# A change to a kernel

A Trainium2 kernel in Tile for eight cores. Each change is traced through the code before it is run; then its result is given, and at the end why.

## The inputs

From the reference program:

~~~python
kernel_name = 'mk_xattn_seq_d1_seqx_r4_71cd49'
_drawn_inputs = setup_float32
def setup_float32(seed: int=0):
    np.random.seed(seed)
    _w = jnp.asarray
    def _rec_inputs():
        import jax
        import jax.numpy as jnp
        _rk = jax.random.key(0)
        x = -0.000125 + 0.9999 * jax.random.normal(jax.random.fold_in(_rk, 1), (16, 112, 512), jnp.float32)
        _lenS = 112 - jax.random.randint(jax.random.fold_in(_rk, 7), (16,), 0, max(1, 112 // 4) + 1, jnp.int32)
        _lenS2 = 375 - jax.random.randint(jax.random.fold_in(_rk, 8), (16,), 0, max(1, 375 // 4) + 1, jnp.int32)
        _ctx_1024P = jax.random.normal(jax.random.fold_in(_rk, 11), (16, 16, 256), jnp.float32)
        _ctx_1024c = jax.random.dirichlet(jax.random.fold_in(_rk, 511), 0.3 * jnp.ones((16,), jnp.float32), (16, 375))
        _ctx_1024t = jnp.einsum('bsk,bkd->bsd', _ctx_1024c, _ctx_1024P)
        _ctx_1024t = _ctx_1024t * jax.lax.rsqrt(jnp.mean(jnp.square(_ctx_1024t)) + 1e-12) * 0.953939
        ctx_1024 = 4.13588e-05 + 0.999923 * (_ctx_1024t + 0.3 * jax.random.normal(jax.random.fold_in(_rk, 611), (16, 375, 256), jnp.float32))
        return (x, ctx_1024)
    x, ctx_1024 = _rec_inputs()
    def _L0_xattn_setup():
        import jax, jax.numpy as jnp
        import numpy as np
        EPS = 1e-06
        def _rmsnorm(x, w):
            var = jnp.mean(jnp.square(x), axis=-1, keepdims=True)
            return x * jax.lax.rsqrt(var + EPS) * w
        key = jax.random.key(0)
        ks = jax.random.split(key, 6)
        B, N, M = (4, 1024, 512)
        d_model, memory_dim = (512, 256)
        hidden_states = jax.random.normal(ks[0], (B, N, d_model), dtype=jnp.float32)
        memory = jax.random.normal(ks[1], (B, M, memory_dim), dtype=jnp.float32)
        W_mem = jax.random.normal(ks[2], (d_model, memory_dim), dtype=jnp.float32) / np.sqrt(memory_dim)
        W_gate = jax.random.normal(ks[3], (d_model, 2 * d_model), dtype=jnp.float32) / np.sqrt(2 * d_model)
        b_gate = jax.random.normal(ks[4], (d_model,), dtype=jnp.float32) * 0.01
        norm_w = jnp.ones((d_model,), dtype=jnp.float32)
        return {'hidden_states': hidden_states, 'memory': memory, 'W_mem': W_mem, 'W_gate': W_gate, 'b_gate': b_gate, 'norm_w': norm_w}
    _L0_xattn_all = _L0_xattn_setup()
    _L0_xattn_in = {k: v for k, v in _L0_xattn_all.items() if k in ('W_mem', 'W_gate', 'b_gate', 'norm_w')}
    del _L0_xattn_all
    return {'x': x, 'ctx_1024': ctx_1024, 'L0_xattn_W_mem': _L0_xattn_in['W_mem'], 'L0_xattn_W_gate': _L0_xattn_in['W_gate'], 'L0_xattn_b_gate': _L0_xattn_in['b_gate'], 'L0_xattn_norm_w': _L0_xattn_in['norm_w']}
def setup_float32(seed=0):
    import zlib
    import numpy as np
    out = dict(_drawn_inputs(seed))
    spreads = {'L0_xattn_norm_w': (1.0, 0.2)}
    factors = {'L0_xattn_b_gate': 50.776}
    for name, (base, spread) in spreads.items():
        noise = np.random.default_rng([zlib.crc32(name.encode()), seed]).standard_normal(out[name].shape)
        drawn = base * np.exp(spread * noise) if base else spread * noise
        out[name] = jnp.asarray(drawn.astype(out[name].dtype))
    for name, factor in factors.items():
        out[name] = (out[name] * factor).astype(out[name].dtype)
    return out
def setup_inputs():
    return {k: jnp.asarray(v).astype(jnp.bfloat16) for k, v in setup_float32(0).items()}
~~~

## The kernel

This version passes the check below.

~~~python
from concourse import mybir
from concourse.libnrt import (
    CoreAddress,
    get_dma_mask_from_physical,
    logical_to_physical_core_id,
)
AF = mybir.ActivationFunctionType
ALU = mybir.AluOpType
AX = mybir.AxisListType
BF = mybir.dt.bfloat16
F32 = mybir.dt.float32
I32 = mybir.dt.int32
SP = mybir.EngineType.SP
POOL = mybir.EngineType.Pool
PE = mybir.EngineType.PE
ACT = mybir.EngineType.Activation
DVE = mybir.EngineType.DVE
NB = 2
N = 112
D = 512
E = 256
M = 375
MP = 125
MT = 3
EPS = 1e-6
FS = D // 8
def input_shard_spec():
    axes = ("core_a", "core_b", "hbm")
    return {
        "x": (axes, None, None),
        "ctx_1024": (axes, None, None),
        "L0_xattn_W_gate": (axes, None),
    }
def kernel(tc, ins, outs):
    nc = tc.nc
    x, mem = ins["x"], ins["ctx_1024"]
    w, wg = ins["L0_xattn_W_mem"], ins["L0_xattn_W_gate"]
    bg, nw = ins["L0_xattn_b_gate"], ins["L0_xattn_norm_w"]
    out = outs[0]
    groups = [list(range(8))]
    with tc.sbuf_pool(name="sb", bufs=1) as sb, tc.psum_pool(name="ps", bufs=1) as ps:
        xn = [sb.tile([N, D], BF, name=f"xn{b}") for b in range(NB)]
        wn = [sb.tile([128, 2, E], BF, name=f"wn{i}") for i in range(2)]
        mn = [sb.tile([MP, MT, E], BF, name=f"mn{b}") for b in range(NB)]
        wgs = sb.tile([FS, 2 * D], BF, name="wgs")
        bgb = sb.tile([N, D], BF, name="bgb")
        nwb = sb.tile([N, D], BF, name="nwb")
        ident = sb.tile([128, 128], BF, name="ident")
        zer = sb.tile([128, D], BF, name="zer")
        epst = sb.tile([128, 1], F32, name="epst")
        mhalf = sb.tile([N, 1], F32, name="mhalf")
        junk = sb.tile([128, 1], F32, name="junk")
        nc.vector.memset(zer[:], 0.0)
        mv = mem.rearrange("b (p t) e -> p b t e", t=MT)
        wv = w.rearrange("(k p) e -> p k e", p=128)
        nc.sync.dma_start(out=xn[0][:], in_=x[0])
        nc.sync.dma_start(out=mn[0][:], in_=mv[:, 0])
        nc.sync.dma_start(out=wn[0][:], in_=wv[:, 0:2])
        nc.sync.dma_start(out=wn[1][:], in_=wv[:, 2:4])
        nc.sync.dma_start(out=wgs[:], in_=wg[:, :])
        nc.sync.dma_start(
            out=bgb[:], in_=bg.rearrange("(o f) -> o f", o=1).broadcast_to([N, D])
        )
        nc.sync.dma_start(out=xn[1][:], in_=x[1])
        nc.sync.dma_start(out=mn[1][:], in_=mv[:, 1])
        nc.sync.dma_start(
            out=nwb[:], in_=nw.rearrange("(o f) -> o f", o=1).broadcast_to([N, D])
        )
        nc.gpsimd.memset(ident[:], 1.0)
        nc.gpsimd.affine_select(
            out=ident[:], in_=ident[:], pattern=[[-1, 128]],
            compare_op=ALU.is_equal, fill=0.0, base=0, channel_multiplier=1,
        )
        nc.vector.memset(epst[:], EPS)
        nc.gpsimd.memset(mhalf[:], -0.5)
        recv = sb.tile([N, 7, NB, D], BF, name="recv")
        mine = [sb.tile([N, D], BF, name=f"mine{b}") for b in range(NB)]
        xT = [sb.tile([128, 4, N], BF, name=f"xT{b}") for b in range(NB)]
        qT = [sb.tile([128, 2, N], BF, name=f"qT{b}") for b in range(NB)]
        mT = [sb.tile([128, 2, M], BF, name=f"mT{b}") for b in range(NB)]
        wT = sb.tile([128, 2, D], BF, name="wT")
        w2T = sb.tile([128, 4, FS], BF, name="w2T")
        part1 = [sb.tile([128, 2, FS], BF, name=f"part1{i}") for i in range(2)]
        partg = sb.tile([128, 2, FS], BF, name="partg")
        full1 = [sb.tile([128, 8, 2, FS], BF, name=f"full1{i}") for i in range(2)]
        fullg = sb.tile([128, 8, 2, FS], BF, name="fullg")
        PT = [sb.tile([MP, MT, N], BF, name=f"PT{b}") for b in range(NB)]
        PTl = sb.tile([MP, N], BF, name="PTl")
        cT = [sb.tile([128, 2, N], BF, name=f"cT{b}") for b in range(NB)]
        def tp():
            return ps.tile([128, 1024], BF, name="tp", tag="tp", bufs=3)
        def mm(shape, name):
            return ps.tile(shape, F32, name=name, tag="mm", bufs=2)
        H = D // 2
        halves = (slice(0, H), slice(H, D))
        g0 = [ps.tile([N, D], F32, name=f"gt0{h}") for h in range(2)]
        g1 = ps.tile([N, D], F32, name="gt1")
        gt = (
            ((halves[0], g0[0][:, 0:H]), (halves[1], g0[1][:, 0:H])),
            ((halves[0], g1[:, 0:H]), (halves[1], g0[0][:, 0:H])),
        )
        def warm(b, n=D):
            nc.tensor.matmul(
                (g0[0], g1, g0[1])[b][:, 0:n], lhsT=zer[:, 0:N], rhs=zer[:, 0:n], start=True, stop=False,
                skip_group_check=True,
            )
        def x_tr(b):
            pt = tp()
            for k in range(4):
                nc.tensor.transpose(
                    pt[:, k * N : (k + 1) * N], xn[b][:, k * 128 : (k + 1) * 128],
                    ident[0:N, 0:N],
                )
            src = pt[:, 0 : 4 * N].rearrange("p (k n) -> p k n", k=4)
            if b == 0:
                for ks in (slice(0, 2), slice(2, 4)):
                    nc.vector.tensor_copy(out=xT[b][:, ks], in_=src[:, ks])
            else:
                nc.vector.tensor_copy(out=xT[b][:], in_=src)
        def q_mm(b):
            qp = (
                mm([128, 2, N], "qp") if b == 0
                else ps.tile([128, 2, N], F32, name="qq", tag="tp", bufs=3)
            )
            for i in range(2):
                for et in range(2):
                    for j in range(2):
                        k = 2 * i + j
                        nc.tensor.matmul(
                            qp[:, et, :], lhsT=wn[i][:, j, et * 128 : (et + 1) * 128],
                            rhs=xT[b][:, k], start=(k == 0 and et == 0),
                            stop=(k == 3 and et == 1), skip_group_check=True,
                        )
            if b == 0:
                nc.vector.tensor_scalar_mul(qT[b][:], qp[:], float(D) ** -0.5)
            else:
                nc.scalar.mul(qT[b][:], qp[:], float(D) ** -0.5)
        def m_tr(b):
            for ets in ((0,), (1,)) if b == 0 else ((0, 1),):
                pt = tp()
                for et in ets:
                    for t in range(MT):
                        nc.tensor.transpose(
                            pt[:, et * 384 + t * 128 : et * 384 + t * 128 + MP],
                            mn[b][:, t, et * 128 : (et + 1) * 128], ident[0:MP, 0:MP],
                        )
                lo, hi = ets[0], ets[-1] + 1
                dst = mT[b][:, lo:hi].rearrange("p e (t m) -> p e t m", t=MT)
                src = pt[:, 0:768].rearrange("p (e t m) -> p e t m", e=2, t=MT)
                yield lambda: nc.vector.tensor_copy(
                    out=dst, in_=src[:, lo:hi, :, 0:MP]
                )
        def w_tr(et):
            pt = tp()
            for k in range(4):
                nc.tensor.transpose(
                    pt[:, k * 128 : (k + 1) * 128],
                    wn[k // 2][:, k % 2, et * 128 : (et + 1) * 128], ident[:],
                )
            return lambda: nc.scalar.mul(wT[:, et, :], pt[:, 0:D], 0.5)
        def wg_tr():
            pt = tp()
            for c in range(8):
                nc.tensor.transpose(
                    pt[:, c * FS : (c + 1) * FS], wgs[:, c * 128 : (c + 1) * 128],
                    ident[0:FS, 0:FS],
                )
            src = pt[:, 0 : 8 * FS].rearrange("p (c f) -> p c f", c=8)
            for i in range(2):
                nc.scalar.copy(part1[i][:], src[:, 2 * i : 2 * i + 2])
            nc.scalar.copy(w2T[:], src[:, 4:8])
        def g_mm():
            gp = mm([128, 2, FS], "gp")
            for et in range(2):
                for k in range(4):
                    nc.tensor.matmul(
                        gp[:, et, :], lhsT=wn[k // 2][:, k % 2, et * 128 : (et + 1) * 128],
                        rhs=w2T[:, k, :], start=(k == 0), stop=(k == 3),
                    )
            nc.scalar.copy(partg[:], gp[:])
        sps, dgs, Ps = {}, {}, {}
        def s_mm(b):
            sps[b] = mm([N, M], "sp")
            for et in range(2):
                nc.tensor.matmul(
                    sps[b][:], lhsT=qT[b][:, et, :], rhs=mT[b][:, et, :],
                    start=(et == 0), stop=(et == 1),
                )
        nmx = [sb.tile([N, 1], F32, name=f"nmx{b}") for b in range(NB)]
        rs = [sb.tile([N, 1], F32, name=f"rs{b}") for b in range(NB)]
        ssum = [sb.tile([N, 1], F32, name=f"ssum{b}") for b in range(NB)]
        def smax(b):
            nc.vector.reduce_max(nmx[b][:], sps[b][:], axis=AX.X, negate=True)
        def sexp(b):
            Ps[b] = sb.tile([N, M], BF, name=f"P{b}")
            nc.scalar.activation(
                Ps[b][:], sps[b][:], AF.Exp, bias=nmx[b][:], scale=1.0,
                accum_out=ssum[b][:],
            )
        def sdiag(b):
            nc.vector.reciprocal(rs[b][:], ssum[b][:])
            dgs[b] = sb.tile([N, N], BF, name=f"dg{b}")
            nc.vector.tensor_scalar_mul(dgs[b][:], ident[0:N, 0:N], rs[b][:])
        def pt_of(b, t):
            return PTl[:] if (b, t) == (0, 2) else PT[b][:, t, :]
        def p_tr(b):
            pp = mm([MP, MT, N], "pp")
            last = ps.tile([MP, N], F32, name="pl", tag="tp", bufs=3) if b == 0 else None
            for t in range(MT):
                nc.tensor.matmul(
                    last[:] if (b, t) == (0, 2) else pp[:, t, :],
                    lhsT=Ps[b][:, t * MP : (t + 1) * MP], rhs=dgs[b][:],
                    start=True, stop=True,
                )
            if b == 0:
                nc.vector.tensor_copy(out=PT[b][:, 0:2], in_=pp[:, 0:2])
                nc.scalar.copy(PTl[:], last[:])
            else:
                nc.scalar.copy(PT[b][:], pp[:])
        def c_mm(b):
            for et in range(2):
                cp = (
                    mm([128, N], "cp") if et == 0
                    else ps.tile([128, N], F32, name="cq", tag="tp", bufs=3)
                )
                for t in range(MT):
                    nc.tensor.matmul(
                        cp[:], lhsT=mn[b][:, t, et * 128 : (et + 1) * 128],
                        rhs=pt_of(b, t), start=(t == 0), stop=(t == MT - 1),
                    )
                nc.scalar.copy(cT[b][:, et, :], cp[:])
        def bias(b, i=0):
            c, g = gt[b][i]
            if b != i:
                nc.vector.tensor_copy(out=g, in_=bgb[:, c])
            else:
                nc.scalar.copy(g, bgb[:, c])
        def gx_mm(b, ks=range(4), sel=(0, 1)):
            for k in ks:
                for c, g in (gt[b][i] for i in sel):
                    nc.tensor.matmul(
                        g, lhsT=xT[b][:, k, :],
                        rhs=full1[k // 2][:, c.start // FS : c.stop // FS, k % 2, :],
                        start=False, stop=False, skip_group_check=True,
                    )
        cxs = ([], [])
        def gate_mm(b, i):
            c, g = gt[b][i]
            for et in range(2):
                nc.tensor.matmul(
                    g, lhsT=cT[b][:, et, :],
                    rhs=fullg[:, c.start // FS : c.stop // FS, et, :],
                    start=False, stop=(et == 1), skip_group_check=True,
                )
        def cx_mm(b, i):
            cx = ps.tile([N, D], F32, name=f"cx{b}", tag="tp", bufs=3)[:, 0:H]
            cxs[b].append(cx)
            for et in range(2):
                nc.tensor.matmul(
                    cx, lhsT=cT[b][:, et, :], rhs=wT[:, et, halves[i]],
                    start=(et == 0), stop=(et == 1),
                )
        th = [sb.tile([N, D], BF, name=f"th{b}") for b in range(NB)]
        gc = [sb.tile([N, D], BF, name=f"gc{b}") for b in range(NB)]
        fu = [sb.tile([N, D], BF, name=f"fu{b}") for b in range(NB)]
        fw = [sb.tile([N, D], BF, name=f"fw{b}") for b in range(NB)]
        sq = [sb.tile([N, D], BF, name=f"sq{b}") for b in range(NB)]
        def tanh(b, i):
            nc.scalar.activation(th[b][:, halves[i]], gt[b][i][1], AF.Tanh, scale=0.5)
        def mix(b, i):
            h = halves[i]
            nc.vector.scalar_tensor_tensor(
                gc[b][:, h], th[b][:, h], 1.0, cxs[b][i], op0=ALU.add, op1=ALU.mult
            )
        def addx(b, i):
            h = halves[i]
            nc.vector.tensor_add(fu[b][:, h], gc[b][:, h], xn[b][:, h])
        ms = sb.tile([N, 1], F32, name="ms")
        rr0 = sb.tile([N, 1], F32, name="rr0")
        def norm_pool():
            nc.vector.tensor_tensor_reduce(
                sq[0][:], fu[0][:], fu[0][:], 1.0 / D, EPS, ALU.mult, ALU.add, ms[:],
            )
            nc.gpsimd.tensor_tensor(rr0[:], ms[:], mhalf[:], op=ALU.pow)
            nc.vector.tensor_mul(fw[0][:], fu[0][:], nwb[:])
        def last0():
            nc.vector.tensor_scalar_mul(mine[0][:], fw[0][:], rr0[:])
        def norm_act(b):
            ss = [sb.tile([N, 1], F32, name=f"ss{b}{i}") for i in range(2)]
            nc.scalar.activation(
                sq[b][:, halves[0]], fu[b][:, halves[0]], AF.Square,
                scale=float(D) ** -0.5, accum_out=ss[0][:],
            )
            nc.vector.tensor_tensor_reduce(
                sq[b][:, halves[1]], fu[b][:, halves[1]], fu[b][:, halves[1]],
                1.0 / D, EPS, ALU.mult, ALU.add, ss[1][:],
            )
            nc.vector.tensor_mul(fw[b][:], fu[b][:], nwb[:])
            rr = sb.tile([N, 1], F32, name=f"rr{b}")
            nc.scalar.activation(
                rr[:], ss[1][:], AF.Abs_reciprocal_sqrt, scale=1.0, bias=ss[0][:]
            )
            nc.vector.tensor_scalar_mul(mine[b][:], fw[b][:], rr[:])
        with tc.manual_schedule(engines={PE, ACT, DVE}):
            nc.scalar.activation(junk[:], epst[:], AF.Exp)
            for i in range(4):
                warm(i % 3)
            x_tr(0)
            warm(0, 256)
            for ev in m_tr(0):
                ev()
            q_mm(0)
            bias(0, 0)
            bias(0, 1)
            wg_tr()
            s_mm(0)
            smax(0)
            w_tr(0)()
            x_tr(1)
            (ev_m1,) = m_tr(1)
            sexp(0)
            ev_m1()
            g_mm()
            pieces = ((full1[0], part1[0]), (full1[1], part1[1]), (fullg, partg))
            with tc.collective(
                replica_groups=groups, shared_outs=[p[0][:] for p in pieces], sems=3
            ) as cg:
                for i, (dst, src) in enumerate(pieces):
                    cg.remote_dma_broadcast_einops(
                        dst[:].rearrange("p r c f -> p r (c f)"),
                        src[:].rearrange("p c f -> p (c f)"),
                        remote_sem=cg.sems[i], repeat="R p f -> S p R f",
                    )
                for i, (dst, src) in enumerate(pieces):
                    cg.wait_inc(cg.sems[i], 16, acquire=[dst[:]])
            q_mm(1)
            gx_mm(0, (0,))
            sdiag(0)
            ev_w1 = w_tr(1)
            p_tr(0)
            ev_w1()
            s_mm(1)
            smax(1)
            gx_mm(0, (1,))
            c_mm(0)
            bias(1, 0)
            sexp(1)
            gx_mm(0, (2, 3))
            gate_mm(0, 0)
            cx_mm(0, 0)
            gate_mm(0, 1)
            cx_mm(0, 1)
            tanh(0, 0)
            tanh(0, 1)
            sdiag(1)
            bias(1, 1)
            p_tr(1)
            gx_mm(1, sel=(0,))
            gx_mm(1, (0,), sel=(1,))
            c_mm(1)
            gx_mm(1, (1, 2, 3), sel=(1,))
            for i in range(2):
                gate_mm(1, i)
                cx_mm(1, i)
            for i in range(2):
                mix(0, i)
            for i in range(2):
                addx(0, i)
            for i in range(2):
                tanh(1, i)
            nc.scalar.activation(junk[:], epst[:], AF.Abs_reciprocal_sqrt)
            norm_pool()
            last0()
            for i in range(2):
                mix(1, i)
            for i in range(2):
                addx(1, i)
            norm_act(1)
        parts = (
            (range(1, 2), range(2, 5, 2), range(5, 7), range(3, 4), range(7, 8)),
            (range(1, 2), range(2, 5, 2), range(5, 7), range(3, 4), range(7, 8)),
        )
        base = (0, len(parts[0]))
        with tc.collective(
            replica_groups=groups, shared_outs=[recv[:]], sems=sum(map(len, parts))
        ) as cc:
            ov = out.rearrange("(r b) n d -> n r b d", b=NB)
            for arm in tc.SwitchCoreId([POOL, SP], n=128):
                rank = arm.logical % 8
                root = arm.logical - rank
                rp = logical_to_physical_core_id(root)
                addr = CoreAddress.from_physical(rp)
                def mask_of(r):
                    return get_dma_mask_from_physical(
                        logical_to_physical_core_id(root + r), rp
                    )
                if rank == 0:
                    cc.wait_entry_barrier(synchronizes=[recv[:]])
                    nc.sync.dma_start(out=ov[:, 0, 0], in_=mine[0][:])
                    for b in range(NB):
                        for g, part in enumerate(parts[b]):
                            rows = slice(part.start, part.stop, part.step)
                            slots = slice(part.start - 1, part.stop - 1, part.step)
                            if b == 0 and 7 in part:
                                nc.sync.dma_start(out=ov[:, 0, 1], in_=mine[1][:])
                            inc = sum(mask_of(r).bit_count() for r in part)
                            cc.wait_inc(
                                cc.sems[base[b] + g], inc,
                                acquire=[recv[:, slots, b, :]],
                            )
                            nc.sync.dma_start(
                                out=ov[:, rows, b], in_=recv[:, slots, b, :]
                            )
                else:
                    for b in range(NB):
                        g = [rank in part for part in parts[b]].index(True)
                        cc.remote_dma(
                            recv[:, rank - 1, b, :], mine[b][:],
                            remote_sem=cc.sems[base[b] + g],
                            pid=addr.pnc, routing_id=addr.rid,
                            dma_engine_mask=mask_of(rank),
                        )
~~~

## The check

Each version is built for the chip and then run in the instruction-level simulator with its race detector on. The run must end, and the outputs must be finite and agree with the reference within bounds. A version can fail by a data race, a semaphore race, a deadlock, NaN or inf, wrong values, a read of memory that it has not written, or a refusal by the build. The simulator fills memory that was never written with NaN and refuses most reads of bytes that still belong to an earlier tile. Tile gives a tile its slot at its first write; tiles of one tag take their slots in the order in which the code first writes them, while other ready work may be reordered; a deadlock over slots is found when the kernel is built. The race detector takes semaphore waits and drains, with what follows from them, as order. Queue order serves between TensorE's matmuls and transposes, except in the row-tile case below; on another engine it does not order a compute instruction's write after an earlier compute instruction's read, whatever the distance. It also counts as data races, when nothing orders them, two engines on one PSUM bank and 32-partition quadrant, reads included; two matmuls from different row tiles of one tiling mode into one bank and quadrant; and two Pool instructions in which different Q7 cores both read or both write the same 16 partitions, the cores being counted from each operand's start partition. A wait on an engine's compute instruction covers its earlier compute instructions. Most reads of SBUF or PSUM bytes last written under another tensor's name are refused, padding included.

## Change 1, to the kernel above

~~~diff
--- before.py
+++ after.py
@@ -1,3 +1,4 @@
+import struct
 from concourse import mybir
 from concourse.libnrt import (
     CoreAddress,
@@ -24,6 +25,10 @@
 MT = 3
 EPS = 1e-6
 FS = D // 8
+XC = 4
+def bf16_floor(v):
+    bits = struct.unpack("<I", struct.pack("<f", v))[0] & 0xFFFF0000
+    return struct.unpack("<f", struct.pack("<I", bits))[0]
 def input_shard_spec():
     axes = ("core_a", "core_b", "hbm")
     return {
@@ -262,7 +267,13 @@
                 )
         th = [sb.tile([N, D], BF, name=f"th{b}") for b in range(NB)]
         gc = [sb.tile([N, D], BF, name=f"gc{b}") for b in range(NB)]
-        fu = [sb.tile([N, D], BF, name=f"fu{b}") for b in range(NB)]
+        fx = [sb.tile([N, XC + D], BF, name=f"fu{b}") for b in range(NB)]
+        fu = [t[:, XC:] for t in fx]
+        rest = EPS * D
+        for i in range(XC):
+            col = bf16_floor(rest**0.5)
+            nc.gpsimd.memset(fx[0][:, i : i + 1], col)
+            rest = max(rest - col * col, 0.0)
         fw = [sb.tile([N, D], BF, name=f"fw{b}") for b in range(NB)]
         sq = [sb.tile([N, D], BF, name=f"sq{b}") for b in range(NB)]
         def tanh(b, i):
@@ -276,13 +287,21 @@
             h = halves[i]
             nc.vector.tensor_add(fu[b][:, h], gc[b][:, h], xn[b][:, h])
         ms = sb.tile([N, 1], F32, name="ms")
+        junkw = sb.tile([N, XC + H], BF, name="junkw")
         rr0 = sb.tile([N, 1], F32, name="rr0")
+        ss00 = sb.tile([N, 1], F32, name="ss00")
+        def square0():
+            nc.scalar.activation(
+                junkw[:], fx[0][:, 0 : XC + H], AF.Square,
+                scale=float(D) ** -0.5, accum_out=ss00[:],
+            )
         def norm_pool():
             nc.vector.tensor_tensor_reduce(
-                sq[0][:], fu[0][:], fu[0][:], 1.0 / D, EPS, ALU.mult, ALU.add, ms[:],
+                sq[0][:, halves[1]], fu[0][:, halves[1]], fu[0][:, halves[1]],
+                1.0 / D, ss00[:], ALU.mult, ALU.add, ms[:],
             )
             nc.gpsimd.tensor_tensor(rr0[:], ms[:], mhalf[:], op=ALU.pow)
-            nc.vector.tensor_mul(fw[0][:], fu[0][:], nwb[:])
+            nc.vector.tensor_mul(fw[0][:], fu[0], nwb[:])
         def last0():
             nc.vector.tensor_scalar_mul(mine[0][:], fw[0][:], rr0[:])
         def norm_act(b):
@@ -295,7 +314,7 @@
                 sq[b][:, halves[1]], fu[b][:, halves[1]], fu[b][:, halves[1]],
                 1.0 / D, EPS, ALU.mult, ALU.add, ss[1][:],
             )
-            nc.vector.tensor_mul(fw[b][:], fu[b][:], nwb[:])
+            nc.vector.tensor_mul(fw[b][:], fu[b], nwb[:])
             rr = sb.tile([N, 1], F32, name=f"rr{b}")
             nc.scalar.activation(
                 rr[:], ss[1][:], AF.Abs_reciprocal_sqrt, scale=1.0, bias=ss[0][:]
@@ -355,6 +374,11 @@
             sdiag(1)
             bias(1, 1)
             p_tr(1)
+            mix(0, 0)
+            addx(0, 0)
+            square0()
+            mix(0, 1)
+            addx(0, 1)
             gx_mm(1, sel=(0,))
             gx_mm(1, (0,), sel=(1,))
             c_mm(1)
@@ -362,10 +386,6 @@
             for i in range(2):
                 gate_mm(1, i)
                 cx_mm(1, i)
-            for i in range(2):
-                mix(0, i)
-            for i in range(2):
-                addx(0, i)
             for i in range(2):
                 tanh(1, i)
             nc.scalar.activation(junk[:], epst[:], AF.Abs_reciprocal_sqrt)
~~~

### Trace

1. The diff, in order.
   - `import struct`, `XC = 4` and `bf16_floor` are host arithmetic.
   - `fx[b]` replaces `fu[b]`: [112, 516] bf16 under the name `fu{b}`, with `fu[b] = t[:, XC:]` as a view. Four Pool memsets fill columns 0..3 of `fx[0]`.
   - New SBUF tiles are `junkw` [112, 260] bf16 and `ss00` [112, 1] F32. New `square0` is an ACT Square with an accumulator output.
   - `norm_pool` reduces only the second half, with `ss00[:]` in the place of `EPS`.
   - Two `tensor_mul` calls take `fu[0]` and `fu[b]` without `[:]`.
   - `mix(0, i)` and `addx(0, i)` move up to just after `p_tr(1)`, with `square0()` after `addx(0, 0)`. The old loops go.
   - No semaphore or PSUM tile is added.

2. Padding constants. `rest = EPS * D` = 5.12e-4, whose root is about 0.022627. In that binade (2^-6 to 2^-5) the bf16 step is 2^-13, about 0.000122. The ratio 0.022627/0.00012207 is about 185.4, so the floor is 185 steps, 0.022583. Its square is about 5.1000e-4, and `rest` falls to about 2.0e-6. The second trip takes a root near 0.0014 and leaves at most about 1.6% of that. The third and fourth shrink it again, and `max(..., 0.0)` keeps the root real. If `rest` reached 0, `bf16_floor(0.0)` packs to 0. Each column is already a bf16 value, so the memset loses nothing. Square with `scale=float(D) ** -0.5` sums col²/512 over the four columns, which gives EPS to far better than the check needs.

3. Does `square0` count EPS once and the first half once? It reads `fx[0][:, 0 : XC + H]`, columns 0..259. Columns 0..3 are constants; columns 4..259 are `fu[0][:, 0:256]`, because the view starts at 4. Then `norm_pool` multiplies `fu[0][:, halves[1]]`, columns 260..515, scales by 1/512, and starts from `ss00`. The result in `ms` is mean square plus EPS, as before. The start value in that argument was not multiplied by 1/D in the old call, since `EPS` stood there unscaled; `ss00` is already scaled by 1/D. The totals agree.

4. Who writes the bytes first? Columns 0..3 of `fx[0]` come from the four memsets, which are written before `square0` in the code and are under the same tile. Columns 4..259 come from `addx(0, 0)`, directly before `square0()`. Columns 260..515 come from `addx(0, 1)`, before `norm_pool`. For b = 1, columns 0..3 of `fx[1]` are never written; are they ever read? `norm_act(1)` reads only `fu[1]`, `fu[1][:, halves[0]]` and `fu[1][:, halves[1]]`, all at column 4 or later. No unwritten byte is read. `sq[0]` is now only half written and has no reader.

5. Operands. The memset on Pool writes SBUF, [112, 1] bf16 at byte offsets 0, 2, 4 and 6, aligned to the element. All four start at partition 0, so each Q7 core keeps its own 16 partitions in each, and the bytes are distinct. `fu` begins 8 bytes into the row, which suits bf16. All inputs start at partition 0, so no vector instruction mixes quadrants. The accumulator output is F32. `fu[0]` is already an access pattern, so leaving off `[:]` passes the same thing, and slicing it again works as slicing a tile's pattern does.

6. Is `ss00[:]` legal where `EPS` was a float? It is F32, [112, 1], one value per partition. The Trainium skill's page on DVE scalar operands says that a scalar may be a [P, 1] operand read per partition, with an fp32 immediate as the other scalar. The signature of `tensor_tensor_reduce` is not printed, so acceptance of a pointer there is the one point the printed lines leave to the builder.

7. Moved work and slots. Order of `tp` tiles from `c_mm(0)`: cq(0), cx(0,0), cx(0,1), cq(1), cx(1,0), cx(1,1), over three slots. If the slots are taken in turn, the write of cx(1,0) takes the one that cx(0,0) held, released once `mix(0, 0)` is done, and the write of cx(1,1) the one that cx(0,1) held, released by `mix(0, 1)`. The first-write order is unchanged, and both mixes now stand before those writes in the code, so the releases come earlier.

8. Can the in-order engines form a cycle? DVE: `sdiag(1)`, mix(0,0), addx(0,0), mix(0,1), addx(0,1). ACT: tanh(0,0), tanh(0,1), bias(1,1), the copy to `PT[1]`, square0, the copies to `cT[1]`. `sdiag(1)` waits for `sexp(1)`, earlier on ACT. mix(0,i) waits for tanh(0,i), earlier on ACT, and for cx_mm(0,i), earlier on PE. The `PT[1]` copy waits for PE, which waits for `dgs[1]` from `sdiag(1)`, ahead of the mixes on DVE. square0 waits for addx(0,0), whose needs all stand ahead of square0. c_mm(1) on PE needs only the `PT[1]` copy, and its slot was cq(0)'s. Every edge points back in program order, so there is no cycle.

9. Data order. square0 reads what DVE wrote, and the reduce reads `ss00` from ACT: both cross engines, and Tile tracks the accesses and adds the waits. addx(0,1) writes columns 260..515 while square0 reads 0..259, which are disjoint. The DVE read-after-write from mix to addx on `gc[0]` was there before; the Trainium skill warns that DVE order alone does not make it safe, and Tile's tracked dependency supplies the wait. Each cx tile holds a whole bank, so mix reading PSUM shares none with the gate matmuls in `g1` and `g0[0]`. `bias(1, 1)` still overwrites `g0[0]` after `tanh(0, 0)`, both on ACT, untouched here.

10. Removed loops: after `cx_mm(1, i)` the mixes of b = 0 no longer stand before `tanh(1, i)`. tanh(1,i) reads `gt[1]` only and writes `th[1]`, so it loses no producer. `norm_pool` and `last0` still follow addx(0, 1). The activation function Square is already used by `norm_act`; table loads are placed by the compiler.

11. Weighing: values, first writes, slot releases and queue order all close. The riskiest new access is the pointer start value `ss00[:]` in the reduce, closed by its F32 [N, 1] shape and by `square0` writing it first; a refusal by the builder is the remaining chance. The forecast is a pass.

Verdict before the run: it passes the check (chance of passing: 82 in 100).

### Result

The version passed the check.

## Why change 1 passed

A near version read memory that it had not written, or went out of bounds:

~~~text
concourse.bass_interp.WorkerFailure: Worker process crashed during simulation: 2 (exit code 1), 3 (exit code 1), 4 (exit code 1), 5 (exit code 1), 6 (exit code 1), 7 (exit code 1)
Worker 2 raised RuntimeError: Attempt to read data for sbuf tensor fu0_163 (id: 52) accessed memory that's partially uninitialized
(The other workers' errors are in this exception's `raised`, and on stderr.)
~~~

From that version to this one:

~~~diff
--- before.py
+++ after.py
@@ -375,5 +375,9 @@
             bias(1, 1)
             p_tr(1)
+            mix(0, 0)
+            addx(0, 0)
             square0()
+            mix(0, 1)
+            addx(0, 1)
             gx_mm(1, sel=(0,))
             gx_mm(1, (0,), sel=(1,))
@@ -383,7 +387,4 @@
                 gate_mm(1, i)
                 cx_mm(1, i)
-            for i in range(2):
-                mix(0, i)
-                addx(0, i)
             for i in range(2):
                 tanh(1, i)
~~~

The place most easily broken is `square0()`. It reads `fx[0][:, 0 : XC + H]`, columns 0 to 259. The four `nc.gpsimd.memset(fx[0][:, i : i + 1], col)` fill columns 0 to 3, and only `addx(0, 0)` fills columns 4 to 259. Here `mix(0, 0)` and `addx(0, 0)` stand directly before `square0()`, so the write is traced first and Tile gives the ACT read a wait on the DVE write.

The near version had `square0()` straight after `p_tr(1)`, with the `mix` and `addx` loop only after the `cx_mm(1, i)` loop. A read traced before a write gets no wait on that write. Its message, "sbuf tensor fu0_163", "partially uninitialized", fits: the tile is named `fu0`, its four pad columns are written and the other 256 read columns are not. The message names no instruction, but `square0()` is the only one in the near version that reads `fx[0]` ahead of `addx(0, 0)`, and the lines that differ only move its producers.

`addx(0, 1)` writes columns 260 to 515, outside that read, so it may follow. The rule, that for most reads each byte read must have been written, comes from the check and the message; the tracking of dependencies comes from the language, not from a skill page.

On a chip. No chip run of this version is shown, and a pass in the simulator leaves that open.

The trace in hindsight. Step 4 decided it: columns 4 to 259 "come from `addx(0, 0)`, directly before `square0()`".

Step 8 is false where it says "c_mm(1) on PE needs only the `PT[1]` copy". Its `cp` also takes an `mm` slot (two buffers), and it reads `mn[1]`. The readers of the earlier `mm` tiles all stand ahead of `c_mm(1)` in program order, so no cycle follows.

Step 6 rested on the unprinted signature of `tensor_tensor_reduce`; the result settles that `ss00[:]` is accepted there. Step 11 called that pointer the riskiest access, while the near version's run shows the order before `square0()` was the one that could break.

To carry over. When a new instruction reads a tile that is partly filled ahead of time, check column by column that the code writes the remaining columns that it reads before that instruction, because in Tile a read traced ahead of its producer gets no wait on it.
